# A change to a kernel

A Trainium2 kernel in Tile. Each change is traced through the code before it is run; then its result is given, and at the end why.

## The inputs

From the reference program:

~~~python
kernel_name = 'mk_adaln_ffn_d2_seqx_r8_8a9123'
~~~

The reference program's inputs, by name, type and shape:

~~~text
x: float32 [128, 32, 256]
itok_B_0_6: int32 [128]
itok_B_1_198: int32 [128]
L0_cond_W: float32 [256, 256]
L0_cond_A: float32 [8, 16, 256]
L0_cond_Bm: float32 [8, 256, 16]
L0_cond_scalings: float32 [8]
L0_ffn_gate_w: float32 [8, 256]
L0_ffn_w1: float32 [8, 128, 256]
L0_ffn_w2: float32 [8, 256, 128]
L0_ffn_w3: float32 [8, 128, 256]
L0_ffn_ws1: float32 [128, 256]
L0_ffn_ws2: float32 [256, 128]
L0_ffn_ws3: float32 [128, 256]
L1_cond_weights: float32 [200, 32, 32]
L1_ffn_w_up: float32 [512, 256]
L1_ffn_w_down: float32 [256, 512]
~~~

## The kernel

This version passes the check below. Parts that the changes do not touch are left out, as marked.

~~~python
from contextlib import ExitStack, nullcontext
from functools import partial
import concourse.bass as bass
import concourse.tile as tile
from concourse import mybir
from concourse._compat import with_exitstack
F32 = mybir.dt.float32
F16 = mybir.dt.float16
BF16 = mybir.dt.bfloat16
I32 = mybir.dt.int32
AF = mybir.ActivationFunctionType
ALU = mybir.AluOpType
AX = mybir.AxisListType
P = 128
D = 256
B, T = 128, 32
NT = B * T // P
GT = 4
NG = NT // GT
GB = GT * P // T
E = 8
FF = 512
EPS = 1e-5
QB = 127.0
MAGIC = 12582912.0
HALF = 1536.0
NSLOT = 71
NSURE = 64
REG = 2 * B * T
MID = range(3, 6)
NFULL = 16
NIDLE = 11
XROWS = E * REG + NFULL * P
PROW = D + E
ROW = PROW + E
NY = 2 * B * T
WCOL = 3 * D
SHARED1 = 6
C_ID, C_H, C_HS = 0, 128, 256
NCONST = C_HS + P
C_A, C_S, C_E16, C_N16 = 0, 2 * P, 2 * P + E, 2 * P + 2 * E
C_W = C_N16 + 2
C_B, C_TRI = C_W + 2 * PROW, C_W + 3 * PROW
C_U = C_TRI + E * E
C_EREG, C_EW, C_I = C_U + P, C_U + P + E, C_U + P + 2 * E
C_T2 = C_I + NSLOT
NPROJ = C_T2 + NT
@with_exitstack
def tile_kernel(
    ctx: ExitStack,
    tc: tile.TileContext,
    x: bass.AP,
    xT_: bass.AP,
    idx0: bass.AP,
    idx1: bass.AP,
    router: bass.AP,
    proj_: bass.AP,
    experts: bass.AP,
    shared_: bass.AP,
    cw: bass.AP,
    updown: bass.AP,
    consts: bass.AP,
    out: bass.AP,
):
    nc = tc.nc
    PSUM = bass.MemoryType.PSUM
    xt = x.rearrange("b t d -> (b t) d").rearrange("(g n p) d -> g p n d", p=P, n=GT)
    ot = out.rearrange("b t d -> (b t) d").rearrange("(g n p) d -> g p n d", p=P, n=2)
    cpool = ctx.enter_context(tc.tile_pool(name="cpool", bufs=1))
    small = ctx.enter_context(tc.tile_pool(name="small", bufs=3))
    psum = ctx.enter_context(tc.tile_pool(name="psum", bufs=2, space=PSUM))
    def bank(tag, name, shape=(P, 512), dtype=F32):
        return psum.tile(list(shape), dtype, tag=tag, name=name)
    turn = [0]
    def evac(dst, src):
        turn[0] += 1
        if turn[0] % 2:
            nc.vector.tensor_copy(dst, src)
        else:
            nc.scalar.copy(dst, src)
    cst = cpool.tile([P, NCONST], F32, name="cst")
    ident = cst[:, C_ID : C_ID + P]
    had = cst[:, C_H : C_H + P]
    hads = cst[:, C_HS : C_HS + P]
    xT = [
        cpool.tile([P, 2, GT * P], F32, tag="x", name=f"xT{g}", bufs=NG) for g in range(NG)
    ]
    bd = cpool.tile([P, NT, P], F32, name="bd")
    upT = cpool.tile([P, 2, FF], BF16, name="upT")
    dnT = cpool.tile([P, 4, D], BF16, name="dnT")
    ones = cpool.tile([P, P], F32, name="ones")
    half = cpool.tile([P, 1], F32, name="half")
    idh = cpool.tile([P, P], F16, name="idh")
    kc = cpool.tile([P, 2, 2], F32, name="kc")
    dram = ctx.enter_context(tc.tile_pool(name="dram", bufs=1, space=bass.MemoryType.DRAM))
    xs = dram.tile([XROWS, ROW], F32, name="xs")
    yt = dram.tile([NY, D], F32, name="yt")
    cs = dram.tile([B, T * T], F32, name="cs")
    work1 = ctx.enter_context(tc.tile_pool(name="work1", bufs=2))
    last = cpool.tile([P, GT, ROW], F32, name=f"hc{NG - 1}")
    ws = cpool.tile([P, WCOL], F32, name="ws")
    ws13 = ws[:, : 2 * D].rearrange("p (k i f) -> p k i f", k=2, i=2)
    ws2T = ws[:, 2 * D :]
    xg = []
    t = {}
    def turn_tokens(tag, k, g):
        t["pt", k, g] = pt = bank(tag, f"pt_h{g}_{k}")
        for n in range(GT):
            nc.tensor.transpose(
                pt[:, n * P : (n + 1) * P], hc[g][:, n, k * P : (k + 1) * P], ident
            )
    def copy_turned(copy, k, g):
        if ("hT", g) not in t:
            t["hT", g] = work1.tile([P, 2, GT * P], F32, tag="hT", name=f"hT{g}")
        copy(t["hT", g][:, k], t["pt", k, g])
    def shared_gate(i, k, g):
        if k == 0:
            t["pgs", i, g] = bank("m", f"pgs{g}_{i}")
        nc.tensor.matmul(
            t["pgs", i, g], ws13[:, k, i], t["hT", g][:, k], start=(k == 0), stop=(k == 1)
        )
    def shared_silu(g):
        t["sils", g] = work1.tile([P, 512], F32, tag="xa", name=f"sils{g}", bufs=4)
        nc.scalar.activation(t["sils", g], t["pgs", 0, g], AF.Silu)
    def shared_hidden(g):
        t["hids", g] = work1.tile([P, 512], F32, tag="xa", name=f"hids{g}", bufs=4)
        nc.vector.tensor_tensor(t["hids", g], t["pgs", 1, g], t["sils", g], ALU.mult)
    def shared_out(h, g):
        t["pos", h, g] = po = bank("o", f"pos{g}_{h}", (P, 2, D))
        for i in range(2):
            n = 2 * h + i
            nc.tensor.matmul(
                po[:, i], t["hids", g][:, n * P : (n + 1) * P], ws2T, start=True, stop=True
            )
    def shared_add(h, g):
        v = xg[g][:, 2 * h : 2 * h + 2]
        nc.vector.tensor_tensor(v, t["pos", h, g], v, ALU.add)
    def shared_up(g):
        for k in range(2):
            turn_tokens("t", k, g)
            copy_turned(evac, k, g)
        for i in range(2):
            for k in range(2):
                shared_gate(i, k, g)
        shared_silu(g)
        shared_hidden(g)
    def shared_down(g):
        for h in range(2):
            shared_out(h, g)
            shared_add(h, g)
    def shared(gs, amid=None):
        for i, g in enumerate(gs):
            shared_up(g)
            if i:
                shared_down(gs[i - 1])
            if i == 2 and amid is not None:
                amid()
        return gs[-1]
    with tc.tile_pool(name="moe", bufs=1) as moe:
        hc = [
            last if g == NG - 1 else moe.tile([P, GT, ROW], F32, name=f"hc{g}") for g in range(NG)
        ]
        wall = moe.tile([P, E * WCOL], F32, name="wall")
        cum = moe.tile([P, NG + 2, E], BF16, name="cum")
        onb = moe.tile([P, P], BF16, name="onb")
        upper = moe.tile([P, P], BF16, name="upper")
        oh = moe.tile([P, NSLOT, E], F32, name="oh")
        tab = moe.tile([P, 2, NSLOT], I32, name="tab")
        many = moe.tile([P, 1], I32, name="many")
        with tc.tile_pool(name="stage", bufs=1) as stage:
            i0 = stage.tile([P, B], I32, name="i0")
            i1 = stage.tile([B, 1], I32, name="i1")
            wc = stage.tile([B, T * T], F32, name="wc")
            ud = stage.tile([P, 2, 1024], F32, name="ud")
            rt = stage.tile([P, 2 * (D + P + E)], F32, name="rt")
            wn = rt[:, : 2 * D].rearrange("p (c d) -> p c d", c=2)
            bn = rt[:, 2 * D : 2 * D + 2 * P].rearrange("p (c d) -> p c d", c=2)
            GW = rt[:, 2 * D + 2 * P :].rearrange("p (c e) -> p c e", c=2)
            pj = stage.tile([P, NPROJ], F32, name="pj")
            AT = pj[:, C_A : C_A + 2 * P].rearrange("p (c d) -> p c d", c=2)
            WT = pj[:, C_W : C_W + 2 * PROW].rearrange("p (c d) -> p c d", c=2)
            BT = pj[:, C_B : C_B + PROW]
            sb = pj[:, C_S : C_S + E]
            tri = pj[:, C_TRI : C_TRI + E * E].rearrange("p (e j) -> p e j", j=E)
            nc.sync.dma_start(pj[:, :C_W], proj_[:, :C_W])
            nc.scalar.dma_start(i0, idx0)
            nc.sync.dma_start(xT[0], xT_[0])
            nc.scalar.dma_start(i1, idx1.rearrange("(b o) -> b o", o=1))
            nc.sync.dma_start(rt, router)
            nc.sync.dma_start(pj[:, C_W:], proj_[:, C_W:])
            for g in range(1, NG):
                nc.sync.dma_start(xT[g], xT_[g])
                if g == 4:
                    nc.sync.dma_start(cst, consts)
            nc.sync.dma_start(ws, shared_)
            nc.sync.dma_start(wall[:, : E * WCOL // 2], experts[:, : E * WCOL // 2])
            nc.sync.dma_start(wall[:, E * WCOL // 2 :], experts[:, E * WCOL // 2 :])
            nc.sync.dma_start(ud, updown)
            zeros = stage.tile([P, ROW], F32, name="zeros")
            cnt = stage.tile([P, E], F32, name="cnt")
            rank_mid = stage.tile([P, len(MID) * GT, E], F32, name="rank_mid")
            row_mid = stage.tile([P, len(MID) * GT, E], F32, name="row_mid")
            span = stage.tile([P, 2, E], F32, name="span")
            taken = stage.tile([P, E], F32, name="taken")
            start = stage.tile([P, E], F32, name="start")
            idle = stage.tile([P, GT * P], BF16, name="idle")
            nc.vector.memset(idle, 0.0)
            with tc.manual_schedule(engines={mybir.EngineType.PE}):
                pi = bank("m", "pidle")
                for _ in range(NIDLE):
                    nc.tensor.matmul(pi, idle[:, :P], idle, start=True, stop=True)
            nc.gpsimd.memset(zeros, 0.0)
            nc.gpsimd.memset(cum[:, 0], 0.0)
            nc.gpsimd.memset(onb, 1.0)
            nc.gpsimd.memset(ones, 1.0)
            nc.gpsimd.memset(half, HALF)
            nc.gpsimd.memset(bd, 0.0)
            def router_columns():
                pt = bank("t", "pt_gw")
                for k in range(3):
                    for c in range(2):
                        nc.tensor.matmul(
                            pt[:, k * E : (k + 1) * E],
                            wn[:, c, k * P : (k + 1) * P]
                            if k < 2
                            else bn[:, c],
                            GW[:, c],
                            start=(c == 0),
# ... lines 229 to 234 left out
            scol = stage.tile([P, 1], F32, name="scol")
            stmp = stage.tile([P, E], F32, name="stmp")
            mask = stage.tile([P, B], F32, name="mask")
# ... lines 238 to 242 left out
            def adapt(g):
                pa = bank("x", f"pa{g}")
                for k in range(2):
                    nc.tensor.matmul(pa, AT[:, k], xT[g][:, k], start=(k == 0), stop=(k == 1))
                xa = work1.tile([P, GT * P], F32, tag="xa", name=f"xa{g}", bufs=4)
                nc.vector.tensor_tensor(
                    xa.rearrange("p (b t) -> p b t", t=T),
                    pa.rearrange("p (b t) -> p b t", t=T),
                    mask[:, g * GB : (g + 1) * GB].unsqueeze(2).to_broadcast([P, GB, T]),
                    ALU.mult,
                )
                return xa
            def project(g, n, xa):
                cols = slice(n * P, (n + 1) * P)
                ph = bank("tmo"[(GT * g + n) % 3], f"ph{g}_{n}", (P, PROW))
                for k in range(2):
                    nc.tensor.matmul(ph, xT[g][:, k, cols], WT[:, k], start=(k == 0), stop=False)
                nc.tensor.matmul(ph, xa[:, cols], BT, start=False, stop=True)
                nc.scalar.copy(hc[g][:, n, :PROW], ph)
            def route(p, g, tiles):
# ... lines 263 to 265 left out
                s = small.tile([P, m, E], F32, tag="s", name=f"s{p}")
# ... lines 267 to 272 left out
                gt = small.tile([P, m, E, E], F32, tag="gt", name=f"gt{p}")
                eq = small.tile([P, m, E, E], F32, tag="eq", name=f"eq{p}")
                with behind_first():
                    nc.vector.tensor_tensor(gt, sj, se, ALU.is_gt)
                    nc.vector.tensor_tensor(eq, sj, se, ALU.is_equal)
# ... lines 278 to 288 left out
                else:
                    rank = small.tile([P, m, E], F32, tag="rank", name=f"rank{p}")
                    row = small.tile([P, m, E], F32, tag="row", name=f"row{p}")
                nc.vector.tensor_reduce(rank, gt, AX.X, ALU.add)
                chosen = small.tile([P, m, E], BF16, tag="ch", name=f"chosen{p}")
                nc.vector.tensor_scalar(chosen, rank, 2.0, None, ALU.is_lt)
                nc.vector.scalar_tensor_tensor(lg, rank, 2.0, s, ALU.is_lt, ALU.mult)
                to = small.tile([P, m, E], F32, tag="to", name=f"to{p}")
# ... lines 297 to 303 left out
                before = small.tile([P, m, E], BF16, tag="before", name=f"before{p}")
# ... lines 305 to 324 left out
            def dispatch(p, g, n0, m, rank, row):
                pick = small.tile([P, 2, m, E], F32, tag="pick", name=f"pick{p}")
# ... lines 327 to 330 left out
                df = small.tile([P, 2, m], F32, tag="df", name=f"df{p}")
                dest = moe.tile([P, 2, m], I32, name=f"dest{p}")
# ... lines 333 to 336 left out
                for n in range(m):
                    for i in range(2):
                        with ExitStack() as stack:
                            if paused:
                                stack.enter_context(tc.issue_after(paused[-1].ins))
# ... lines 342 to 353 left out
                    if n % 2:
                        most = small.tile([1, 1], I32, tag="most", name=f"most{p}_{n}")
# ... lines 356 to 362 left out
            def behind_first():
                return tc.issue_after(chosen_first[0]) if chosen_first else nullcontext()
            def share():
# ... lines 366 to 368 left out
                lim = stage.tile([P, E], F32, name="lim")
                nt = stage.tile([P, E], F32, name="ntm")
                st = stage.tile([P, E, E], F32, name="stm")
                where = stage.tile([P, E], F32, name="where")
# ... lines 373 to 381 left out
                nc.vector.tensor_tensor(span[:, 1], span[:, 0], nt, ALU.add)
                nc.vector.tensor_scalar(span, span, float(NFULL), None, ALU.min)
                nc.vector.tensor_tensor(taken, span[:, 1], span[:, 0], ALU.subtract)
                nc.vector.tensor_scalar(taken, taken, float(P), None, ALU.mult)
# ... lines 386 to 394 left out
                full = stage.tile([P, n, E], F32, name="full")
                def wide(v):
                    return v.unsqueeze(1).to_broadcast([P, n, E])
# ... lines 398 to 401 left out
            def ternary_weights():
                rs = stage.tile([P, 2], F32, name="rs")
                part = stage.tile([P, 2, 16], F32, name="part")
# ... lines 405 to 416 left out
                wscale = stage.tile([P, 2], F32, name="wscale")
                wrec = stage.tile([P, 2], F32, name="wrec")
                nc.vector.tensor_scalar(wscale, pw, 1.0 / (FF * D), EPS, ALU.mult, ALU.max)
                nc.vector.reciprocal(wrec, wscale)
                k0 = stage.tile([P, 1], F32, name="k0")
# ... lines 422 to 424 left out
                k1 = stage.tile([P, 2], F32, name="k1")
# ... lines 426 to 436 left out
            def slot_table():
# ... lines 438 to 440 left out
                nt = stage.tile([P, E], F32, name="nt")
                nc.vector.tensor_scalar(nt, cnt, 1.0 / P, 127.0 / 256, ALU.mult, ALU.add)
                nc.vector.tensor_scalar(nt, nt, MAGIC, -MAGIC, ALU.add, ALU.add)
                st = stage.tile([P, E, E], F32, name="st")
                left = stage.tile([P, 2, E], F32, name="left")
# ... lines 446 to 450 left out
                base = stage.tile([P, E], F32, name="base")
# ... lines 452 to 454 left out
                ended = stage.tile([P, NSLOT, E], F32, name="ended")
                sums = stage.tile([P, 2, NSLOT], F32, name="sums")
                for v, lo, n in ((span, 0, NFULL), (left, NFULL, NSLOT - NFULL)):
                    it = pj[:, C_I : C_I + n].unsqueeze(2).to_broadcast([P, n, E])
                    part = slice(lo, lo + n)
                    for k, o in enumerate((oh[:, part], ended[:, part])):
                        with behind_first():
                            nc.vector.tensor_tensor(
                                o, it, v[:, k].unsqueeze(1).to_broadcast([P, n, E]), ALU.is_ge
# ... lines 464 to 471 left out
                nc.vector.tensor_copy(many, left[:, 1, E - 1 : E])
                ti = pj[:, C_I : C_I + NSLOT - NFULL]
                inside = stage.tile([P, NSLOT - NFULL], F32, name="inside")
                nc.vector.scalar_tensor_tensor(
                    inside, ti, left[:, 1, E - 1 : E], ti, ALU.is_lt, ALU.mult
                )
                nc.vector.scalar_tensor_tensor(
                    tab[:, 1, NFULL:], inside, float(P), sums[:, 1, NFULL:], ALU.mult, ALU.add
                )
            def pad():
                ends = small.tile([P, E], I32, tag="ends", name="ends")
                nc.vector.tensor_tensor(ends, cnt, pj[:, C_EREG : C_EREG + E], ALU.add)
                rows = nc.values_load_multi_w_load_instructions(
                    ends[0:1, :],
                    engines=[mybir.EngineType.SP],
                    min_val=0,
                    max_val=E * REG - P,
                    skip_runtime_bounds_check_because="a count of at most 4096 past a region's start",
                )[1]
                for e in range(E):
                    ins = nc.sync.dma_start(xs[bass.ds(rows[e], P), :], zeros).ins
                    tc.declare_no_dep(ins, group="xs", reason="no pair has a row of the padding")
                    tc.add_to_no_dep_group("xs", ins)
            def mixes():
                tc.keep_in_program_order(
                    nc.gpsimd.indirect_dma_start(
                        out=wc,
                        out_offset=None,
                        in_=cw.rearrange("s c d -> s (c d)"),
                        in_offset=bass.IndirectOffsetOnAxis(ap=i1, axis=0),
                    )
                )
                nc.sync.dma_start(cs, wc)
                csv = cs.rearrange("(n q) (c d) -> q c n d", q=4, d=T)
                for q in range(4):
                    rows = slice(32 * q, 32 * q + 32)
                    nc.sync.dma_start(bd[rows, :, rows], csv[q])
            parts = [(0, range(0, 2)), (0, range(2, 4)), *((g, range(GT)) for g in range(1, NG))]
            with tc.manual_schedule(engines={mybir.EngineType.PE}):
                xa = adapt(0)
                router_columns()
            nc.vector.tensor_copy(upper, pj[:, C_U : C_U + P])
            for n in range(GT):
                project(0, n, xa)
            for g in range(1, NG):
                xa = adapt(g)
                if g == 1:
                    route(0, *parts[0])
                for n in range(GT):
                    if n == GT - 1:
                        route(g, *parts[g])
                    project(g, n, xa)
                if g == MID[0]:
                    mixes()
            for g in range(NG):
                xg.append(cpool.tile([P, GT, D], F32, tag="x", name=f"x{g}", bufs=NG))
                nc.sync.dma_start(xg[g], xt[g])
            route(NG, *parts[NG])
            tc.keep_in_program_order(nc.vector.tensor_copy(idh, ident))
            slot_table()
            pad()
            left = shared(range(0, SHARED1), ternary_weights)
        tc.no_sync_barrier()
        with tc.tile_pool(name="work2", bufs=3, reuse_waits="tile") as work:
            regs = {}
            why = "a sum over a one-hot row: one of eight columns, or one of 256 starts of tiles"
            def reg(engine, which, j, most):
                key = (engine, j // 16)
                if key not in regs:
                    lo = 16 * (j // 16)
                    regs[key] = nc.values_load_multi_w_load_instructions(
                        tab[0:1, which, lo : min(lo + 16, NSLOT)],
                        engines=[engine],
                        min_val=0,
                        max_val=most,
                        skip_runtime_bounds_check_because=why,
                    )[1]
                return regs[key][j % 16]
            SLOTS = [min(2, NSLOT - lo) for lo in range(0, NSLOT, 2)]
            xts = {}
            def fetch(u):
                xin = work.tile([P, SLOTS[u], ROW], F32, tag="xin", name=f"xin{u}", bufs=6)
                if 2 * u < NFULL:
                    rows = slice(E * REG + 2 * u * P, E * REG + 2 * (u + 1) * P)
                    nc.sync.dma_start(xin, xs[rows].rearrange("(i p) d -> p i d", p=P))
                else:
                    for i in range(SLOTS[u]):
                        r = reg(mybir.EngineType.SP, 1, 2 * u + i, (E * REG) - P)
                        nc.sync.dma_start(xin[:, i], xs[bass.ds(r, P), :])
                xts[u] = xin
            def turn_rows(u):
                m, xin = SLOTS[u], xts[u]
                pt = bank("t", f"pt_s{u}", (P, m, 2, P))
                for i in range(m):
                    for k in range(2):
                        nc.tensor.transpose(
                            pt[:, i, k], xin[:, i, k * P : (k + 1) * P], ident
                        )
                xT = work.tile([P, m, 2, P], F32, tag="xTs", name=f"xTs{u}")
                evac(xT, pt)
                cm = small.tile([P, m, 2, E], F32, tag="cm", name=f"cm{u}")
                c = small.tile([P, m, 2], F32, tag="c", name=f"c{u}", bufs=4)
                to = small.tile([P, m], I32, tag="to2", name=f"to2_{u}", bufs=12)
                nc.vector.tensor_tensor(
                    cm,
                    xin[:, :, D:].rearrange("p i (w e) -> p i w e", e=E),
                    oh[:, 2 * u : 2 * u + m].unsqueeze(2).to_broadcast([P, m, 2, E]),
                    ALU.mult,
                )
                nc.vector.tensor_reduce(c, cm, AX.X, ALU.add)
                nc.vector.tensor_scalar(to, c[:, :, 1], float(NY), None, ALU.add)
                return xT, c, to
            def gate_up(i, u, xT):
                m = SLOTS[u]
                if i == 0:
                    pgs[u] = bank("m", f"pg{u}", (P, m, 2, P))
                w = reg(mybir.EngineType.PE, 0, 2 * u + i, (E - 1) * WCOL)
                for k in range(2):
                    nc.tensor.matmul(
                        pgs[u][:, i].rearrange("p a f -> p (a f)"),
                        xT[:, i, k],
                        wall[:, bass.ds(w + k * D, D)],
                        start=(k == 0),
                        stop=(k == 1),
                    )
            def hide(u, c):
                m, pg = SLOTS[u], pgs.pop(u)
                sil = work.tile([P, m, P], F32, tag="sil", name=f"sil{u}")
                hid = work.tile([P, m, P], F32, tag="hid", name=f"hid{u}")
                for i in range(m):
                    ci = c[:, i, 0:1]
                    nc.scalar.activation(sil[:, i], pg[:, i, 0], AF.Silu, scale=ci)
                    nc.vector.scalar_tensor_tensor(
                        hid[:, i], pg[:, i, 1], ci, sil[:, i], ALU.mult, ALU.mult
                    )
                return hid
            def turn_hidden(u, hid):
                m = SLOTS[u]
                ph = bank("x", f"phd{u}", (P, m, P))
                for i in range(m):
                    nc.tensor.transpose(ph[:, i], hid[:, i], ident)
                hT = work.tile([P, m, P], F32, tag="hidT", name=f"hidT{u}")
                evac(hT, ph)
                return hT
            def down(u, hT, to):
                m = SLOTS[u]
                po = bank("o", f"po{u}", (P, m, D))
                for i in range(m):
                    w = reg(mybir.EngineType.PE, 0, 2 * u + i, (E - 1) * WCOL)
                    nc.tensor.matmul(
                        po[:, i], hT[:, i], wall[:, bass.ds(w + 2 * D, D)], start=True, stop=True
                    )
                y = work.tile([P, m, D], F32, tag="y", name=f"y{u}", bufs=8)
                evac(y, po)
                for i in range(m):
                    ins = nc.gpsimd.indirect_dma_start(
                        out=yt,
                        out_offset=bass.IndirectOffsetOnAxis(ap=to[:, i : i + 1], axis=0),
                        in_=y[:, i],
                        in_offset=None,
                        bounds_check=NY - 1,
                        oob_is_err=False,
                    ).ins
                    tc.declare_no_dep(ins, group="yt", reason="every pair has its own row")
                    tc.add_to_no_dep_group("yt", ins)
            NU = NSURE // 2
            AHEAD = 4
            count = nc.values_load(
                many[0:1, 0:1],
                min_val=0,
                max_val=NSLOT - NFULL,
                skip_runtime_bounds_check_because="a sum of eight counts / 128, rounded up",
            )
            for u in range(AHEAD):
                fetch(u)
            pgs, turned, cols, tos, hids = {}, {}, {}, {}, {}
            def gates(u):
                for i in range(SLOTS[u]):
                    gate_up(i, u, turned[u])
                hids[u] = hide(u, cols[u])
            late, nxt = NU - 2, SHARED1
            ordered = {mybir.EngineType.PE, mybir.EngineType.DVE}
            with tc.manual_schedule(engines=ordered):
                for s in range(NU):
                    if s + AHEAD < NU:
                        fetch(s + AHEAD)
                    turned[s], cols[s], tos[s] = turn_rows(s)
                    if s == 1:
                        shared_down(left)
                    if s < late:
                        if s >= 1:
                            gates(s - 1)
                        if s >= 2:
                            hids[s - 2] = turn_hidden(s - 2, hids[s - 2])
                    else:
                        gate_up(0, s - 1, turned[s - 1])
                        hids[s - 2] = turn_hidden(s - 2, hids[s - 2])
                        gate_up(1, s - 1, turned[s - 1])
                        hids[s - 1] = hide(s - 1, cols[s - 1])
                    for u in range(s - 3, s - 2 if s < late else s - 1):
                        if u in tos and u >= 0:
                            down(u, hids.pop(u), tos.pop(u))
                u = NU - 1
                gate_up(0, u, turned[u])
                hids[u - 1] = turn_hidden(u - 1, hids[u - 1])
                gate_up(1, u, turned[u])
                hids[u] = hide(u, cols[u])
                down(u - 1, hids.pop(u - 1), tos.pop(u - 1))
                turn_tokens("t", 0, nxt)
                copy_turned(nc.vector.tensor_copy, 0, nxt)
                hids[u] = turn_hidden(u, hids[u])
                turn_tokens("t", 1, nxt)
                down(u, hids.pop(u), tos.pop(u))
                copy_turned(nc.scalar.copy, 1, nxt)
            with tc.If(count > NSURE - NFULL):
                for u in range(NU, len(SLOTS)):
                    fetch(u)
                    turned[u], cols[u], tos[u] = turn_rows(u)
                    gates(u)
                    down(u, turn_hidden(u, hids.pop(u)), tos.pop(u))
    G3 = NT // 2
    work = ctx.enter_context(tc.tile_pool(name="work3", bufs=2, reuse_waits="tile"))
    TG = 2 * P
    yv = yt.rearrange("(g n p r) d -> g p n r d", n=2, p=P, r=2)
    def x_of(n):
        return xg[n // GT][:, n % GT]
    BOTH = range(2)
    def load(tiles, g):
        if 0 in tiles:
            t["y2", g] = work.tile([P, 2, 2, D], F32, tag="y2", name=f"y2_{g}", bufs=3)
        part = slice(tiles[0], tiles[-1] + 1)
        nc.sync.dma_start(t["y2", g][:, part], yv[g][:, part])
    def combine(engine, tiles, r, g):
        lo, hi = tiles[0], tiles[-1] + 1
        v = xg[g // 2][:, 2 * (g % 2) + lo : 2 * (g % 2) + hi]
        engine.tensor_tensor(v, v, t["y2", g][:, lo:hi, r], ALU.add)
    def condition(tiles, g):
        if 0 in tiles:
            t["py", g] = bank(place("py", g), f"py{g}", (P, 2, TG))
        pa = t["py", g]
        for i in tiles:
            n = 2 * g + i
            for k in range(2):
                nc.tensor.matmul(
                    pa[:, k, i * P : (i + 1) * P],
                    x_of(n)[:, k * P : (k + 1) * P],
                    bd[:, n],
                    start=True,
                    stop=True,
                )
    def second_half(g):
        t["y1", g] = work.tile([P, TG], F32, tag="y1", name=f"y1_{g}")
        t["yT", g] = work.tile([P, 2, TG], F32, tag="yT", name=f"yT{g}")
        nc.scalar.copy(t["y1", g], t["py", g][:, 1])
    def halves(k, g):
        nc.vector.tensor_tensor(
            t["yT", g][:, k], t["py", g][:, 0], t["y1", g], ALU.subtract if k else ALU.add
        )
    def transform1(i, g):
        if i == 0:
            t["pf", g] = bank("t", f"pf{g}", (P, 2, D))
        for k in range(2):
            nc.tensor.matmul(
                t["pf", g][:, i, k * P : (k + 1) * P],
                t["yT", g][:, k, i * P : (i + 1) * P],
                hads,
                start=True,
                stop=True,
            )
    def largest1(g):
        t["m", g] = small.tile([P, 2], F32, tag="m", name=f"m{g}")
        nc.vector.tensor_reduce(
            t["m", g], t["pf", g], AX.X, ALU.max, apply_absolute_value=True
        )
    def least1(g):
        m = t["m", g]
        nc.vector.scalar_tensor_tensor(m, t["pf", g][:, :, 0], EPS, m, ALU.max, ALU.max)
    def scale1(g):
        t["ms", g] = ms = small.tile([P, 2, 2], F32, tag="ms", name=f"ms{g}")
        for i in range(2):
            nc.vector.tensor_scalar(
                ms[:, 0, i : i + 1],
                t["pf", g][:, i, 0:1],
                t["m", g][:, i : i + 1],
                1.0 / QB,
                ALU.max,
                ALU.mult,
            )
    def inverse1(g):
        nc.vector.reciprocal(t["ms", g][:, 1], t["ms", g][:, 0])
    def worth(g):
        t["s2", g] = s2 = small.tile([P, 2, 2], F32, tag="s2", name=f"s2_{g}", bufs=6)
        nc.gpsimd.tensor_tensor(s2, t["ms", g], t["ms", g], ALU.mult)
        nc.gpsimd.tensor_tensor(s2, s2, kc, ALU.mult)
    def quantize1(i, g):
        if i == 0:
            t["q1", g] = work.tile([P, 2, D], F16, tag="q1", name=f"q1_{g}")
        nc.scalar.activation(
            t["q1", g][:, i],
            t["pf", g][:, i],
            AF.Identity,
            bias=half,
            scale=t["ms", g][:, 1, i : i + 1],
        )
    def turn1(g):
        t["pq", g] = bank("x", f"pq{g}", (P, 2, TG), F16)
        for k in range(2):
            for i in range(2):
                nc.tensor.transpose(
                    t["pq", g][:, k, i * P : (i + 1) * P],
                    t["q1", g][:, i, k * P : (k + 1) * P],
                    idh,
                )
    def integers1(g):
        t["qT", g] = work.tile([P, 2, TG], BF16, tag="qT", name=f"qT{g}")
        nc.scalar.activation(t["qT", g], t["pq", g], AF.Copy, bias=-HALF)
    def up(h, g):
        t["pu", h, g] = pu = bank("m", f"pu{g}_{h}", (P, 2, TG))
        for i in range(2):
            f = 2 * h + i
            for k in range(2):
                nc.tensor.matmul(
                    pu[:, i],
                    upT[:, k, f * P : (f + 1) * P],
                    t["qT", g][:, k],
                    start=(k == 0),
                    stop=(k == 1),
                )
    def relu(h, g):
        t["rl", h, g] = work.tile([P, 2, TG], F32, tag="rl", name=f"rl{g}_{h}", bufs=3)
        nc.scalar.activation(t["rl", h, g], t["pu", h, g], AF.Relu)
    def square(h, g):
        pu = t["pu", h, g]
        if h == 0:
            t["r", g] = work.tile([P, 2, TG], F32, tag="r", name=f"r{g}")
        nc.vector.scalar_tensor_tensor(
            pu if h else t["r", g], pu, 0.0, t["rl", h, g], ALU.max, ALU.mult
        )
    def outermost(k, g):
        if k == 0:
            t["c", g] = work.tile([P, 2, 2, TG], F32, tag="c4", name=f"c{g}")
        pu, r, c = t["pu", 1, g], t["r", g], t["c", g]
        if k == 0:
            nc.vector.tensor_tensor(c[:, 0], pu, r, ALU.add)
        else:
            nc.vector.tensor_tensor(c[:, 1], r, pu, ALU.subtract)
    def outer(engine, k, g):
        if k == 0:
            t["b", g] = work.tile([P, 4, TG], F32, tag="b4", name=f"b{g}")
        c, bv = t["c", g], t["b", g].rearrange("p (s v) t -> p s v t", v=2)
        engine.tensor_tensor(
            bv[:, :, k], c[:, :, 0], c[:, :, 1], ALU.subtract if k else ALU.add
        )
    def transform2(i, g):
        t["pr", i, g] = pr = bank("o", f"pr{g}_{i}", (P, FF))
        for f in range(4):
            nc.tensor.matmul(
                pr[:, f * P : (f + 1) * P],
                t["b", g][:, f, i * P : (i + 1) * P],
                had,
                start=True,
                stop=True,
            )
    def largest2(i, g):
        if i == 0:
            t["m2", g] = small.tile([P, 2], F32, tag="m2", name=f"m2_{g}")
        nc.vector.tensor_scalar(
            t["m2", g][:, i : i + 1],
            t["pr", i, g][:, 0:1],
            1.0 / QB,
            t["s2", g][:, 1, i : i + 1],
            ALU.mult,
            ALU.max,
        )
    def inverse2(tiles, g):
        if 0 in tiles:
            t["sc", g] = small.tile([P, 2], F32, tag="sc2", name=f"sc2_{g}")
        part = slice(tiles[0], tiles[-1] + 1)
        nc.vector.reciprocal(t["sc", g][:, part], t["m2", g][:, part])
    def quantize2(i, g):
        if i == 0:
            t["q2", g] = work.tile([P, 2, FF], F16, tag="q2", name=f"q2_{g}")
        nc.scalar.activation(
            t["q2", g][:, i],
            t["pr", i, g],
            AF.Identity,
            bias=half,
            scale=t["sc", g][:, i : i + 1],
        )
    def dequant(g):
        t["dq", g] = small.tile([P, 2], F32, tag="dq", name=f"dq{g}", bufs=4)
        nc.gpsimd.tensor_tensor(t["dq", g], t["m2", g], t["s2", g][:, 0], ALU.mult)
    def turn2(i, g):
        if i == 0:
            t["pq2", g] = bank("x", f"pq2_{g}", (P, 2, 4, P), F16)
        for f in range(4):
            nc.tensor.transpose(
                t["pq2", g][:, i, f], t["q2", g][:, i, f * P : (f + 1) * P], idh
            )
    def integers2(tiles, g):
        if 0 in tiles:
            t["qT2", g] = work.tile([P, 2, 4, P], BF16, tag="qT2", name=f"qT2_{g}")
        part = slice(tiles[0], tiles[-1] + 1)
        nc.scalar.activation(t["qT2", g][:, part], t["pq2", g][:, part], AF.Copy, bias=-HALF)
    def down2(i, g):
        if i == 0:
            t["pd", g] = bank("t", f"pd{g}", (P, 2, D))
            t["o", g] = work.tile([P, 2, D], F32, tag="o", name=f"o{g}")
        for f in range(4):
            nc.tensor.matmul(
                t["pd", g][:, i], t["qT2", g][:, i, f], dnT[:, f], start=(f == 0), stop=(f == 3)
            )
    def output(i, g):
        nc.vector.scalar_tensor_tensor(
            t["o", g][:, i],
# ... lines 887 to 896 left out
    WORK = {
# ... lines 898 to 941 left out
    FIRST = {
# ... lines 943 to 951 left out
    SECOND = {
# ... lines 953 to 955 left out
    LATE = {
# ... lines 957 to 960 left out
    LAST = {
# ... lines 962 to 967 left out
    SHARED = {
# ... lines 969 to 983 left out
    PLACES = [
# ... lines 985 to 995 left out
    BANKS = {
# ... lines 997 to 1012 left out
    def place(kind, g):
        return "o" if kind == "py" and 1 <= g <= 3 else BANKS[kind][0]
    begun_shared = [(n, SHARED1) for n in ("th0", "th1", "hT0", "hT1")]
    def plan():
        SEM = 6
        SLACK = 10
# ... lines 1019 to 1034 left out
        def path(n):
            if n not in behind:
                whole = {**LAST, **WORK}
                after = [path(m) for m in whole if n in whole[m][4]]
                behind[n] = whole[n][3] + SEM + max(after + [0])
            return behind[n]
# ... lines 1041 to 1052 left out
        def done(n):
            return begun[n] + jobs[n][3] + SEM
# ... lines 1055 to 1094 left out
    engines = {getattr(mybir.EngineType, e) for e in ("PE", "Activation", "DVE", "Pool", "SP")}
    with tc.manual_schedule(engines=engines):
        for what, g in plan():
            what(g)
def _constants():
    import numpy as np
    h = np.ones((1, 1), np.float32)
    while h.shape[0] < P:
        h = np.block([[h, h], [h, -h]])
    c = np.zeros((P, NCONST), np.float32)
    c[:, C_ID : C_ID + P] = np.eye(P)
    c[:, C_H : C_H + P] = h
    c[:, C_HS : C_HS + P] = h / 16.0
    return c
def _patterns(c):
    import numpy as np
    p = np.arange(P)
    e = np.arange(E)
    c[:, C_TRI : C_TRI + E * E] = (e[None, :] < e[:, None]).reshape(1, -1)
    c[:, C_E16 : C_E16 + E] = p[:, None] // 16 == e[None, :]
    c[:, C_N16] = p // 16
    c[:, C_U : C_U + P] = p[:, None] < p[None, :]
    c[:, C_EREG : C_EREG + E] = e[None, :] * REG
    c[:, C_EW : C_EW + E] = e[None, :] * WCOL
    c[:, C_I : C_I + NSLOT] = np.arange(NSLOT)[None, :]
    c[:, C_T2 : C_T2 + NT] = 2 * (np.arange(NT)[None, :] * P + p[:, None]) - NY
# ... lines 1121 to 1157 left out
def kernel(**inputs):
# ... lines 1159 to 1163 left out
    for name, a in _layouts(inputs).items():
        a = np.ascontiguousarray(a)
        arrays[f"in_{name}"] = a
        args.append(
            nc.dram_tensor(f"in_{name}", a.shape, mybir.dt.from_np(a.dtype), kind="ExternalInput").ap()
        )
    args.append(nc.dram_tensor("out_0", (B, T, D), F32, kind="ExternalOutput").ap())
    with tile.TileContext(nc) as tc:
        tile_kernel(tc, *args)
    r = run_bass_kernel_spmd(nc, [arrays], core_ids=[0])
    return r.results[0]["out_0"]
~~~

## The check

Each version is built for the chip and then run in the instruction-level simulator with its race detector on. The run must end, and the outputs must be finite and agree with the reference within bounds. A version can fail by a data race, a semaphore race, a deadlock, NaN or inf, wrong values, a read of memory that it has not written, or a refusal by the build. The simulator fills memory that was never written with NaN and refuses most reads of bytes that still belong to an earlier tile. Tile gives a tile its slot at its first write; tiles of one tag take their slots in the order in which the code first writes them, while other ready work may be reordered; a deadlock over slots is found when the kernel is built.

## Change 1, to the kernel above

~~~diff
--- before.py
+++ after.py
@@ -683,7 +683,7 @@
                 turn_tokens("t", 1, nxt)
                 down(u, hids.pop(u), tos.pop(u))
                 copy_turned(nc.scalar.copy, 1, nxt)
-            with tc.If(count > NSURE - NFULL):
+            with tc.If(count > 60):
                 for u in range(NU, len(SLOTS)):
                     fetch(u)
                     turned[u], cols[u], tos[u] = turn_rows(u)
~~~

### Trace

1. The diff has one hunk. The guard of the tail block goes from `tc.If(count > NSURE - NFULL)` to `tc.If(count > 60)`. Inside it are `fetch`, `turn_rows`, `gates`, `turn_hidden` and `down` for u in `range(NU, len(SLOTS))`, hence tags "xin", "xTs", "sil", "hid", "hidT", "y" and banks "t", "m", "x", "o". No shape, tag, pool or index changes.

2. Numbers. NSURE = 64 and NFULL = 16, so the old threshold is 48. NSLOT = 71, so `SLOTS` has 36 entries: 35 of size 2 and a last one of size 1. NU = 32. The unconditional loop runs s = 0..31, and with the last `down(u, ...)` for u = 31 it covers slots 0..63. The conditional block covers u = 32..35, which is slots 64..70.

3. What is `count`? It is loaded from `many[0:1, 0:1]`, written by `nc.vector.tensor_copy(many, left[:, 1, E - 1 : E])`. The loop `for v, lo, n in ((span, 0, NFULL), (left, NFULL, NSLOT - NFULL))` uses `left` for the slots from 16 on, so `left[:, 1, E - 1]` is the running end of the last expert: the number of tiles outside the first 16. The load states `max_val=NSLOT - NFULL`, which is 55. Some lines of `slot_table` are left out, but the printed bounds text says "a sum of eight counts / 128, rounded up".

4. Can `count > 60` be true? The bound is 55, so it cannot. The arithmetic agrees: 2 * 4096 = 8192 pairs make 64 whole tiles, and eight experts rounded up add at most 7, giving 71; less 16 is 55. The block is therefore dead on every input that the kernel admits. A comparison of a register value with 60 is as legal in form as one with 48, so the changed operand itself shows no ground for a refusal.

5. Is the block needed on the drawn inputs? `nt` is `cnt / P + 127/256`, then rounded through MAGIC, so cnt = 1000 gives 7.8125 + 0.496 = 8.309, rounded to 8, the ceiling. The counts sum to 8192. The sum of ceilings is 64 only if every count is a multiple of 128. With eight data-dependent counts the remainders sum to a multiple of 128, typically about 4 * 128, so the total is near 68. `taken` is capped by `tensor_scalar(span, span, float(NFULL), None, ALU.min)` to at most 16 in all, so count is at least 48 and typically near 52. Fewer taken tiles would only raise it. Slots 64 to about 67 hold real pairs.

6. Who else processes those slots? `turn_rows` and `down` are called for u = 0..31 in the ordered loop and for u >= 32 only inside the If. The `SHARED`/`WORK` plan starts from `shared` work and `yt` loads; the printed job functions contain no expert matmul. No printed line writes the `yt` rows of slots 64 and up.

7. What do the missing rows hold? `yt = dram.tile([NY, D], F32, name="yt")` has NY = 8192 rows, one per pair ("every pair has its own row"). The printed writer is the scatter in `down`, with destination `to`; no memset or DMA of zeros targets it (`zeros` goes to `xs`). Each skipped pair therefore leaves a row of 256 floats unwritten. Could padded slots fill them? Their index is c + NY with c zero for zero weights, so it is 8192, above `bounds_check=NY - 1`, and the write is dropped.

8. Who reads them? `load` does `nc.sync.dma_start(t["y2", g][:, part], yv[g][:, part])`, and yv covers all 8192 rows: 16 groups of 2 * 128 tokens * 2 rows. `combine` then adds `t["y2", g][:, lo:hi, r]` into `xg`. Unwritten DRAM is filled with NaN. `condition` uses the `xg` rows as the stationary operand against `bd`, where a NaN times zero is still NaN.

9. Ordering and deadlock. The skipped branch removes only work inside a discrete unit. The instructions in it are still built, so slot allocation at build time is unchanged; semaphores over an untaken block are handled as in the false case of the original. No new race or wait arises from the constant.

10. Weighing. The certain part is that slots 64..70 never run. The data-dependent part is that at least one holds pairs, which fails only when all eight counts divide by 128. The first symptom forecast is NaN from unwritten `yt` rows entering `combine`. The same fact could be reported as a read of unwritten memory, but NaN fill makes NaN the likelier report; finite wrong values would need stale rows, which nothing supplies.

Verdict before the run: it produces NaN or inf (chance of passing: 4 in 100).

### Result

The version produced NaN or inf.

~~~text
NonfiniteError: yt_83 has 1792 nan elements, 1.3671875%
~~~

## Why change 1 failed

Another version passed the same check. Against the failing version:

~~~diff
--- before.py
+++ after.py
@@ -25,7 +25,7 @@
 MAGIC = 12582912.0
 HALF = 1536.0
 NSLOT = 71
-NSURE = 64
+NSURE = 68
 REG = 2 * B * T
 MID = range(3, 6)
 NFULL = 16
@@ -683,7 +683,7 @@
                 turn_tokens("t", 1, nxt)
                 down(u, hids.pop(u), tos.pop(u))
                 copy_turned(nc.scalar.copy, 1, nxt)
-            with tc.If(count > 60):
+            with tc.If(count > NSURE - NFULL):
                 for u in range(NU, len(SLOTS)):
                     fetch(u)
                     turned[u], cols[u], tos[u] = turn_rows(u)
~~~

The condition of `with tc.If(count > 60):` can never hold. `count` is the number of tiles beyond the first `NFULL`, and `max_val=NSLOT - NFULL` bounds it by 71 - 16 = 55. The slots from 64 on are computed only in that block (`NU = NSURE // 2` = 32, two slots per step), so pairs sorted there never reach the scatter in `down`, the only printed writer of `yt`. Their rows keep the NaN fill, and `load` reads them.

The message fits: 1792 / 0.013671875 = 131072 elements = 128 · 2 · 2 · 256, one full `y2` load. 1792 = 7 · 256, so seven whole rows of that load are missing. That the load is the flagged instruction is likely; the message names only `yt_83`.

The rule comes from the code: the guard must be true whenever a tile lies past `NSURE`. `count > NSURE - NFULL` ensured this in the passing kernel (count above 48 means more than 64 tiles). The repair's second hunk restores that expression, a real cure. `NSURE = 68` only moves the boundary: 34 steps cover slots 0 to 67 and the guard becomes 52. Alone, with 60 kept, it would still lose slots 68 to 70 (not run).

A chip would be harmed too: the expert outputs of those pairs are never computed, and leftover DRAM contents are added instead (not run).

The trace in hindsight. Step 4 decided the case: the bound is 55, so 60 is out of reach; steps 6 to 8 carry it to unwritten `yt` rows. The numbers recount: 36 entries in `SLOTS`, 64 + 7 = 71 tiles at most, 16 groups of 512 rows = 8192. Step 5's total "near 68" was an estimate about data not printed. The result settles only that at least one slot past 63 held pairs, since seven rows of one load were missing. Step 3 leaned on left-out lines of `slot_table` for the meaning of `left`, backed by the printed bounds text. Step 9 rested on a guess about how an untaken block is built. Step 10 expected the NaN at `combine`; the message names `yt_83`, one stage earlier.

To carry over. When a change replaces the threshold of a runtime guard, compare it with the stated bound of the register, and check that the guard is true for every value at which the unconditional loop leaves work undone.
